# Moving the per-head rescaling of the fp16 attention operands onto the key side, with preset constant rows and single wide expansions on GpSimd

A Trainium2 kernel in raw Bass, reviewed for correctness before it was run.

## The reference

~~~python
import numpy as np
import jax
import jax.numpy as jnp
def _softmax(x, axis=-1):
    return jax.nn.softmax(x, axis=axis)
def _gelu(x):
    return jax.nn.gelu(x, approximate=True)
def _silu(x):
    return jax.nn.silu(x)
def _sigmoid(x):
    return jax.nn.sigmoid(x)
def _layernorm(x, axis=-1, eps=1e-05):
    m = jnp.mean(x, axis=axis, keepdims=True)
    v = jnp.var(x, axis=axis, keepdims=True)
    return (x - m) / jnp.sqrt(v + eps)
def _scatter_add(tgt, idx, src, axis=0):
    return tgt.at[idx].add(src)
def _segment_sum(src, seg, n):
    return jax.ops.segment_sum(src, seg, n)
kernel_name = 'mk_prb_d1_jaxref_r4_5739b7'
def setup_inputs(seed: int=0):
    np.random.seed(seed)
    _w = jnp.asarray
    def _L0_attn_setup():
        import jax, jax.numpy as jnp
        import numpy as np
        NUM_HEADS = 16
        key = jax.random.key(seed)
        k1, k2, k3 = jax.random.split(key, 3)
        B, D, N = (2, 512, 256)
        x = jax.random.normal(k1, (B, D, N), dtype=jnp.float32)
        W_qkv = jax.random.normal(k2, (N, 3 * N), dtype=jnp.float32) * (1.0 / np.sqrt(N))
        b_qkv = jax.random.normal(k3, (3 * N,), dtype=jnp.float32) * 0.01
        return {'x': x, 'W_qkv': W_qkv, 'b_qkv': b_qkv}
    _L0_attn_in = _L0_attn_setup()
    def _L0_ffn_setup():
        import jax, jax.numpy as jnp
        import numpy as np
        D_MODEL = 256
        EXPANSION = 4
        D_HIDDEN = D_MODEL * EXPANSION
        NUM_STAGES = int(np.log2(D_HIDDEN))
        def butterfly(y, weights, dim):
            lead = y.shape[:-1]
            for stage in range(weights.shape[0]):
                s = 2 ** stage
                nb = dim // (2 * s)
                yr = y.reshape(*lead, nb, 2, s)
                a = yr[..., 0, :]
                b = yr[..., 1, :]
                w = weights[stage].reshape(nb, s, 2, 2)
                na = w[..., 0, 0] * a + w[..., 0, 1] * b
                nb2 = w[..., 1, 0] * a + w[..., 1, 1] * b
                y = jnp.stack([na, nb2], axis=-2).reshape(*lead, dim)
            return y
        key = jax.random.key(seed)
        ks = jax.random.split(key, 6)
        B, S = (4, 512)
        x = jax.random.normal(ks[0], (B, S, D_MODEL), jnp.float32)
        W_exp = jax.random.normal(ks[1], (D_MODEL, D_HIDDEN), jnp.float32) * 0.02
        b_exp = jnp.zeros((D_HIDDEN,), jnp.float32)
        up_weights = jax.random.normal(ks[2], (NUM_STAGES, D_HIDDEN // 2, 2, 2), jnp.float32) * 0.02
        up_bias = jnp.zeros((D_HIDDEN,), jnp.float32)
        down_weights = jax.random.normal(ks[3], (NUM_STAGES, D_HIDDEN // 2, 2, 2), jnp.float32) * 0.02
        W_con = jax.random.normal(ks[4], (D_HIDDEN, D_MODEL), jnp.float32) * 0.02
        b_con = jnp.zeros((D_MODEL,), jnp.float32)
        down_bias = jnp.zeros((D_MODEL,), jnp.float32)
        return dict(x=x, W_exp=W_exp, b_exp=b_exp, up_weights=up_weights, up_bias=up_bias, down_weights=down_weights, W_con=W_con, b_con=b_con, down_bias=down_bias)
    _L0_ffn_in = _L0_ffn_setup()
    _d = {'L0_attn_x': _L0_attn_in['x'], 'L0_attn_W_qkv': _L0_attn_in['W_qkv'], 'L0_attn_b_qkv': _L0_attn_in['b_qkv'], 'L0_ffn_W_exp': _L0_ffn_in['W_exp'], 'L0_ffn_b_exp': _L0_ffn_in['b_exp'], 'L0_ffn_up_weights': _L0_ffn_in['up_weights'], 'L0_ffn_up_bias': _L0_ffn_in['up_bias'], 'L0_ffn_down_weights': _L0_ffn_in['down_weights'], 'L0_ffn_W_con': _L0_ffn_in['W_con'], 'L0_ffn_b_con': _L0_ffn_in['b_con'], 'L0_ffn_down_bias': _L0_ffn_in['down_bias']}
    _x0 = _d['L0_attn_x']
    _d['L0_attn_x'] = jax.random.normal(jax.random.fold_in(jax.random.key(seed), 1), (2, 4096, 256), dtype=_x0.dtype)
    del _x0
    return _d
def reference(L0_attn_x, L0_attn_W_qkv, L0_attn_b_qkv, L0_ffn_W_exp, L0_ffn_b_exp, L0_ffn_up_weights, L0_ffn_up_bias, L0_ffn_down_weights, L0_ffn_W_con, L0_ffn_b_con, L0_ffn_down_bias):
    def _L0_attn_ref(x, W_qkv, b_qkv):
        import jax, jax.numpy as jnp
        import numpy as np
        NUM_HEADS = 16
        B, D, N = x.shape
        H = NUM_HEADS
        p = N // H
        qkv = (x @ W_qkv + b_qkv).reshape(B, D, 3, H, p).transpose(2, 0, 3, 1, 4)
        q, k, v = (qkv[0], qkv[1], qkv[2])
        scores = jax.nn.softmax(jnp.einsum('bhip,bhjp->bhij', q, k), axis=-1)
        out = jnp.einsum('bhij,bhjp->bhip', scores, v)
        return out.reshape(B, D, N)
    def _L0_ffn_ref(x, W_exp, b_exp, up_weights, up_bias, down_weights, W_con, b_con, down_bias):
        import jax, jax.numpy as jnp
        import numpy as np
        D_MODEL = 256
        EXPANSION = 4
        D_HIDDEN = D_MODEL * EXPANSION
        NUM_STAGES = int(np.log2(D_HIDDEN))
        def butterfly(y, weights, dim):
            lead = y.shape[:-1]
            for stage in range(weights.shape[0]):
                s = 2 ** stage
                nb = dim // (2 * s)
                yr = y.reshape(*lead, nb, 2, s)
                a = yr[..., 0, :]
                b = yr[..., 1, :]
                w = weights[stage].reshape(nb, s, 2, 2)
                na = w[..., 0, 0] * a + w[..., 0, 1] * b
                nb2 = w[..., 1, 0] * a + w[..., 1, 1] * b
                y = jnp.stack([na, nb2], axis=-2).reshape(*lead, dim)
            return y
        h = jnp.einsum('bsd,dh->bsh', x, W_exp) + b_exp
        h = butterfly(h, up_weights, D_HIDDEN)
        h = jax.nn.gelu(h + up_bias, approximate=False)
        h = butterfly(h, down_weights, D_HIDDEN)
        y = jnp.einsum('bsh,hd->bsd', h, W_con) + b_con
        return y + down_bias
    x = L0_attn_x
    xn = _layernorm(x, axis=-1)
    x = x + _L0_attn_ref(xn, L0_attn_W_qkv, L0_attn_b_qkv) + _L0_ffn_ref(xn, L0_ffn_W_exp, L0_ffn_b_exp, L0_ffn_up_weights, L0_ffn_up_bias, L0_ffn_down_weights, L0_ffn_W_con, L0_ffn_b_con, L0_ffn_down_bias)
    return x
_drawn_inputs = setup_inputs
def setup_inputs(seed=0):
    import zlib
    import numpy as np
    out = dict(_drawn_inputs(seed))
    spreads = {'L0_ffn_b_exp': (0.0, 0.1),
     'L0_ffn_up_bias': (0.0, 0.1),
     'L0_ffn_b_con': (0.0, 0.1),
     'L0_ffn_down_bias': (0.0, 0.1)}
    factors = {'L0_attn_b_qkv': 4.322}
    for name, (base, spread) in spreads.items():
        noise = np.random.default_rng([zlib.crc32(name.encode()), seed]).standard_normal(out[name].shape)
        drawn = base * np.exp(spread * noise) if base else spread * noise
        out[name] = jnp.asarray(drawn.astype(out[name].dtype))
    for name, factor in factors.items():
        out[name] = (out[name] * factor).astype(out[name].dtype)
    return out
~~~

## The kernel before

This version passed the check below.

Parts that the change does not touch are left out, as marked.

~~~python
from contextlib import ExitStack
from itertools import accumulate
import concourse.bass as bass
from concourse import mybir
F32 = mybir.dt.float32
BF16 = mybir.dt.bfloat16
F32R = mybir.dt.float32r
F16 = mybir.dt.float16
I32 = mybir.dt.int32
ALU = mybir.AluOpType
ACT = mybir.ActivationFunctionType
AX_X = mybir.AxisListType.X
P = 128
BANK = 512
EPS = 1e-5
HEADS = 16
BOUND = 2.0 ** 15
EXPONENT_BITS = 0x7F800000
class Chain:
    def __init__(self, engine, sem, done=0):
        self.engine, self.sem, self.done = engine, sem, done
    def __call__(self, instruction):
# ... lines 23 to 25 left out
def attention_and_butterfly_ffn(nc, x, w_qkv, b_qk_columns, b_v, w_exp, b_exp, up_planes, up_bias_columns, down_planes,
                                w_con_t, b_con, down_bias, out):
    B, N, D = x.shape
    HD = D // HEADS
    KD = D // P
    TILES = B * N // P
    CT = BANK // P
    CHUNKS = TILES // CT
    HID = w_exp.shape[1]
    HT = HID // P
    STAGES = up_planes.shape[0]
    PAIRS = HID // 2
    QB = 2048
    SUPER = B * N * HEADS // QB
    QG = QB // BANK
    QT = QB // P
    KT = N // P
    PARTS = 2
    ROWS = 3 * HD
    VW = 32
    SUMMED = HD + 1
    MAX_PARTS = 2
    HALF_N = N // 2
    HALF_P = P // 2
    UNITS = KT // 2
    EXPS = QG * KT
    PIECES = N // BANK
    TILES_ALL = SUPER * QT
    UNITS_ALL = SUPER * UNITS
    TURN_TILE = 1
    AHEAD = QT + 3
    COLUMNS = PIECES - 1
    PAIRS_OF_TILE = PIECES // 2
    PAIRED = QT + TURN_TILE
    WEIGHT_OPS = 36
    LOWEST = -3.4e38
    BEFORE_PLANES = (BANK // 2 + 4 * QB + 2 * QT * COLUMNS + 2 * KT * VW + QB + HALF_N + BANK // 2 + QT * VW + QT
                     + MAX_PARTS * QT // 2 + P + QT + 2 * BANK) - (2 * BANK + 2 * HT * BANK)
    q_dram = nc.dram_tensor("q_parts", [PARTS, B * D, N], F16, kind="Internal").ap()
    k_dram = nc.dram_tensor("k_parts", [PARTS, B * D, N], F16, kind="Internal").ap()
    diff_dram = nc.dram_tensor("k_difference_parts", [PARTS, B * D, BANK], F16, kind="Internal").ap()
    v_dram = nc.dram_tensor("v_columns", [CHUNKS, P, CT, D], F32, kind="Internal").ap()
    xnt_dram = nc.dram_tensor("xn_transposed", [P, KD, B * N], F32, kind="Internal").ap()
    x_tiles = x.rearrange("b (t p) d -> p (b t) d", p=P)
    out_tiles = out.rearrange("b (t p) d -> p (b t) d", p=P)
    with ExitStack() as ctx:
        before_ffn = ctx.enter_context(ExitStack())
        def sb(name, shape, dt=F32, until=ctx):
            return until.enter_context(nc.sbuf_tensor(name, shape, dt))
        def sem(name):
            return ctx.enter_context(nc.semaphore(name))
        psum = ctx.enter_context(nc.psum_tensor("psum", [P, 8, BANK], F32))
# ... lines 78 to 127 left out
        LOADS, K_LOADS = 6, 9
        def load_q(sp, head, half, slot, halves=(0, 1)):
            rows = bass.ds(HD * head, HD)
            for lower in (HALF_P * n for n in halves):
                for first, part in enumerate((0, 0, 1)):
                    src = q_dram[part, rows, QB * half:QB * half + QB]
                    dst = q_halves[lower + HD * first:lower + HD * first + HD, slot, :]
                    sp.dma_start(dst, src).then_inc(s_q[slot], 16)
        def load_k(sp, head, slot, halves=(0, 1), difference=True):
            rows = bass.ds(HD * head, HD)
            for half in halves:
                for first, part in enumerate((0, 1, 0)):
                    src = k_dram[part, rows, HALF_N * half:HALF_N * half + HALF_N]
                    lower = HALF_P * half + HD * first
                    sp.dma_start(k_halves[lower:lower + HD, slot, :], src).then_inc(s_k[slot], 16)
            for first, part in enumerate((0, 1, 0)) if difference else ():
                lower = HALF_P + HD * first
                sp.dma_start(k_diff[slot][lower:lower + HD, :], diff_dram[part, rows, :]).then_inc(s_k[slot], 16)
        ps_xt, ps_qk, ps_v = psum[:, 0:2, :], psum[:, 2:6, :], psum[:, 6:8, :]
        s_w = sem("weights_loaded")
        s_minus = sem("minus_k_made")
        s_ident = sem("ident_made")
        s_x = [sem(f"x_loaded{n}") for n in range(2)]
        s_moments = sem("moments_done")
        s_std = sem("std_done")
        s_rstd = sem("rstd_done")
        s_nbias = sem("minus_mean_scaled")
        s_squares = sem("w_qk_and_b_qk_squared")
        s_lengths_ps = sem("lengths_summed")
        s_scales = sem("scales_chain")
        s_root = sem("lengths_done")
# ... lines 159 to 180 left out
        def from_chunk(m):
            return ps_qk[:, m, :].rearrange("p (k t) -> p t k", t=QT) if m < KD else ps_qk[:, m, :]
        def in_chunk_order(m, dst):
            return dst.rearrange("p (t k) -> p t k", t=QT) if m < KD else dst
        IDENT = 10
# ... lines 186 to 190 left out
        IN_ROW = CHUNKS // B
        DIFF_FROM, DIFF_TO = IN_ROW - 2, IN_ROW - 1
        with nc.Block() as block:
            @block.gpsimd
            def _(pool):
                nc.gpsimd.memset(ident[:, :], 0.0).then_inc(s_ident, 1)
                nc.gpsimd.memset(ident_bf[:, :], 0.0).then_inc(s_ident, 1)
                nc.gpsimd.memset(one[:, :], 1.0).then_inc(s_ident, 1)
                nc.gpsimd.memset(eps[:, :], EPS).then_inc(s_ident, 1)
                nc.gpsimd.memset(ones_sq[:, :], 1.0).then_inc(s_ident, 1)
                nc.gpsimd.memset(heads_of[:, :], 1.0).then_inc(s_ident, 1)
                pool.wait_ge(s_ident, 6)
                for m in (ident, ident_bf):
                    nc.gpsimd.affine_select(out=m[:, :], in_=m[:, :], compare_op=ALU.not_equal, fill=1.0,
                                            base=0, pattern=[[-1, P]], channel_multiplier=1).then_inc(s_ident, 1)
                nc.gpsimd.affine_select(out=heads_of[:, :], in_=heads_of[:, :], compare_op=ALU.is_ge, fill=0.0,
                                        base=0, pattern=[[-HD, P // HD]], channel_multiplier=1).then_inc(s_ident, 1)
                pool.wait_ge(s_ident, 9)
                nc.gpsimd.affine_select(out=heads_of[:, :], in_=heads_of[:, :], compare_op=ALU.is_ge, fill=0.0,
                                        base=HD - 1, pattern=[[HD, P // HD]], channel_multiplier=-1).then_inc(s_ident, 1)
                pool.wait_ge(s_ident, IDENT)
                pool.wait_ge(s_w, 16 * 5)
                nc.gpsimd.tensor_tensor(btail[:, 0, :], btail[:, 0, :], btail[:, 1, :], ALU.add).then_inc(s_res, 1)
                pool.wait_ge(s_res, 1)
                tail_bias = btail[:, 0, :].unsqueeze(1).to_broadcast([P, CT, D])
                with pool.Fori(0, CHUNKS) as c:
                    pool.wait_ge(s_xn, CT * c + CT)
                    tiles = y[:, bass.ds(CT * c, CT), :]
                    nc.gpsimd.tensor_tensor(tiles, tiles, tail_bias, ALU.add).then_inc(s_res, 1)
            @block.sync
            def _(sp):
# ... lines 222 to 231 left out
                def step(c, i, p, before, left):
# ... lines 233 to 239 left out
                    for m in range(2 * KD):
                        sp.wait_ge(s_parts, 2 * KD * c + m + 1)
                        rows = bass.ds(D * b + P * (m % KD), P)
                        dst = (q_dram if m < KD else k_dram)[:, rows, bass.ds(BANK * of_row, BANK)]
                        sp.dma_start(dst.rearrange("n r k -> r n k"), parts[:, PARTS * m:PARTS * m + PARTS, :])\
                          .then_inc(s_parts_out[m], 16)
                    if of_row == DIFF_TO:
                        for k in range(KD):
                            sp.wait_ge(s_diff_low, KD * b + k + 1)
                            rows = bass.ds(D * b + P * k, P)
                            sp.dma_start(diff_dram[:, rows, :].rearrange("n r k -> r n k"),
                                         diff_parts[:, PARTS * k:PARTS * k + PARTS, :]).then_inc(s_diff_out, 16)
                    sp.wait_ge(s_v, 2 * c + 2)
                    sp.dma_start(v_dram[c, :, :, :], v_sb[:, p, :, :]).then_inc(s_v_out[p], 16)
                    if c == IN_ROW + 1:
                        for m in range(2 * KD):
                            sp.wait_ge(s_parts_out[m], 16 * IN_ROW)
                        sp.wait_ge(s_diff_out, 16 * KD)
                    if c in (IN_ROW + 1, IN_ROW + 2):
                        load_k(sp, 0, 0, halves=(c - IN_ROW - 1,), difference=c == IN_ROW + 2)
                    if c in (IN_ROW + 3, IN_ROW + 4):
                        load_q(sp, 0, 0, 0, halves=(c - IN_ROW - 3,))
                chunk_loop(step)
            @block.scalar
            def _(act):
                def deviation(c, p):
                    act.wait_ge(s_moments, 2 * CT * c + 2 * CT)
                    nc.scalar.activation(std[:, p, :], mv[:, CT * p:CT * p + CT, 1], ACT.Sqrt, bias=eps[:, :]).then_inc(s_std, 1)
                def x_tile(c, t):
                    return y[:, bass.ds(CT * c + t, 1), :].rearrange("p o d -> p (o d)")
                def normalise(c, p):
                    act.wait_ge(s_nbias, c + 1)
# ... lines 272 to 324 left out
            def _(dve):
# ... lines 326 to 337 left out
                def scale_mean(c, p):
# ... lines 339 to 343 left out
                    nc.vector.scalar_tensor_tensor(nbias[:, p, :], mv[:, CT * p:CT * p + CT, 0], -1.0, rstd[:, p, :],
                                                   ALU.mult, ALU.mult).then_inc(s_nbias, 1)
                def low_turned(c, q):
                    if c > 1:
                        dve.wait_ge(s_v_ps, 2 * (c - 1))
                    for k in range(KD):
                        dve.wait_ge(s_xt, KD * c + k + 1)
                        nc.vector.tensor_tensor(xt_low[:, KD * q + k, :], ps_xt[:, k, :], xt_high[:, KD * q + k, :].bitcast(F32),
                                                ALU.subtract).then_inc(s_xt_low, 1)
                for c in range(2):
                    moments(c, 0, c, again=False)
# ... lines 355 to 390 left out
                def low_part(c, m):
                    dve.wait_ge(s_high, 2 * KD * c + m + 1)
                    high = in_chunk_order(m, parts[:, PARTS * m, :])
                    nc.vector.scalar_tensor_tensor(in_chunk_order(m, parts[:, PARTS * m + 1, :]), from_chunk(m),
                                                   bqk[:, m:m + 1], high, ALU.add, ALU.subtract).then_inc(s_parts, 1)
                def step(c, i, p, before, left):
                    if left > 2:
# ... lines 398 to 405 left out
                    for m in range(KD, 2 * KD):
# ... lines 407 to 410 left out
                        if of_row == DIFF_TO:
                            dve.wait_ge(s_high, 2 * KD * c + m + 1)
                            dve.wait_ge(s_kept, KD * b + k + 1)
                            nc.vector.tensor_tensor(k_kept[:, k, :], k_kept[:, k, :], ps_qk[:, m, :], ALU.subtract).then_inc(s_diff, 1)
                        low_part(c, m)
                    if of_row == DIFF_TO:
                        for k in range(KD):
                            dve.wait_ge(s_diff_high, KD * b + k + 1)
                            nc.vector.tensor_tensor(diff_parts[:, PARTS * k + 1, :], k_kept[:, k, :],
                                                    diff_parts[:, PARTS * k, :], ALU.subtract).then_inc(s_diff_low, 1)
                    if before > 1:
                        dve.wait_ge(s_v_out[p], 16 * i)
# ... lines 423 to 501 left out
        PIECE = [(1, 0), (1, 1), (0, 0), (1, 2), (0, 1), (0, 2), (1, 3), (0, 3)]
        DIFFERENCE, MERGED = 3, 6
        SCORE = [(r // 2 % 2, 2 * (r // 4) + r % 2) for r in range(2 * QG)]
        LAST_OF_HALF = [max(r for r in range(2 * QG) if SCORE[r][0] == h) for h in range(2)]
# ... lines 506 to 514 left out
        PAIR = [(1, 0), (0, 0), (1, 1), (0, 1)]
# ... lines 516 to 528 left out
                    use((n + 1, j), False)
        vector_uses, scalar_uses = list(accumulate(by_vector)), list(accumulate(by_scalar))
        def region(n):
            return psum[:, bank_of[n], :]
        def spilled(n):
            return PAIRS_OF_TILE * PAIRED + n - PAIRED + 1
        s_qx = sem("q_rows_expanded")
        s_kx = sem("k_rows_expanded")
        s_lowest = sem("maxima_preset")
        s_ones = sem("k_ones_made")
        s_ones_in = sem("k_ones_in_place")
        s_vc = [sem(f"v_cols_loaded{n}") for n in range(2)]
        s_set = sem("constants_set")
        s_region = sem("region_multiplied")
        s_region_free = sem("region_reduced")
        s_diff_ps = sem("difference_multiplied")
        s_spilled = sem("difference_rectified")
        s_fin = sem("maxima_finished")
        s_neg_in = sem("neg_rows_in_place")
        s_score = sem("scores_multiplied")
# ... lines 549 to 556 left out
        FIN = 3
# ... lines 558 to 587 left out
        LAST = UNITS_ALL - UNITS
        def turned_weights(m):
            return psum[:, 4 + m % 3, 0:D]
        def wait_for_stores(engine):
            for m in range(2 * KD):
                engine.wait_ge(s_parts_out[m], 16 * CHUNKS)
            for p in range(2):
                engine.wait_ge(s_v_out[p], 16 * CHUNKS // 2)
                engine.wait_ge(s_xt_out[p], 16 * CHUNKS // 2)
        with nc.Block() as block:
            @block.gpsimd
            def _(pool):
                q_chain, k_chain = Chain(pool, s_qx), Chain(pool, s_kx)
                def expand_q(m):
                    if m > 1:
                        pool.wait_ge(s_exp, EXPS * (m - 1))
                    pool.wait_ge(s_q[m % 2], 16 * LOADS * (m // 2 + 1))
                    head = m // 2 % HEADS
                    for lower in (0, HALF_P):
                        rows = slice(lower, lower + ROWS)
                        q_chain(nc.gpsimd.tensor_scalar(q_rows[m % 2][rows, :], q_halves[rows, m % 2, :],
                                                        unscales[rows, head:head + 1], None, ALU.mult))
                def expand_k(n):
                    if n > 1:
                        pool.wait_ge(s_exp, EXPS * 2 * (n - 1))
                    pool.wait_ge(s_k[n % 2], 16 * K_LOADS * (n // 2 + 1))
                    head = HEADS + n % HEADS
                    for lower in (0, HALF_P):
                        rows = slice(lower, lower + ROWS)
                        k_chain(nc.gpsimd.tensor_scalar(k_rows[n % 2][rows, :], k_halves[rows, n % 2, :],
                                                        unscales[rows, head:head + 1], None, ALU.mult))
                expand_k(0)
                expand_q(0)
                wait_for_stores(pool)
                nc.gpsimd.memset(probs[0:MAX_PARTS, 2, :], 1.0).then_inc(s_ones, 1)
                ones = Chain(pool, s_set)
                ones(nc.gpsimd.memset(v_cols[:, :, HD:HD + 1], 1.0))
                chain = Chain(pool, s_fold)
                chain(nc.gpsimd.memset(w_up[:, 2, :], 0.0))
                pool.dma_start(w_up[:, 0:KD, :], w_exp.rearrange("(k p) n -> p k n", p=P)).then_inc(s_wld, 16)
                pool.dma_start(w_up[0:1, 2, :], row(b_exp, 1)).then_inc(s_wld, 16)
                pool.dma_start(w_down_t[:, :, :], w_con_t.rearrange("(k p) n -> p k n", p=P)).then_inc(s_wld, 16)
                turns = [(w_up, 3, up_planes, s) for s in range(STAGES)]
                turns += [(w_down_t, KD, down_planes, s) for s in reversed(range(STAGES))]
                rows_of_turns = [(n, r) for n, turn in enumerate(turns) for r in range(turn[1])]
                mult, add = ALU.mult, ALU.add
                def load_planes(n):
                    _, _, src, s = turns[n]
                    flat = src[s].rearrange("a b k -> (a b k)")
                    pool.dma_start(planes[:, n % 2, :, :].rearrange("p a k -> p (a k)"), row(flat)).then_inc(s_plane[n % 2], 16)
                def fold_weights(k):
                    n, r = rows_of_turns[k // 6]
# ... lines 640 to 648 left out
                    if k % 6 == 0:
                        if r == 0:
                            if n + 1 < len(turns):
                                load_planes(n + 1)
                            if n == 0:
                                pool.wait_ge(s_wld, 48)
                            pool.wait_ge(s_plane[n % 2], 16 * (n // 2 + 1))
                        nc.gpsimd.tensor_tensor(tmp(0), a, plane(0, 0), mult).then_inc(s_fold, 1)
                        chain.done += 1
                    if k % 6 == 1:
                        nc.gpsimd.tensor_tensor(tmp(1), b, plane(0, 1), mult).then_inc(s_fold, 1)
                        chain.done += 1
                    if k % 6 == 2:
# ... lines 662 to 668 left out
                def scale_and_add(s):
                    pool.wait_ge(s_recip, s + 1)
                    dims = o_t[:, :, 0:HD]
                    chain(nc.gpsimd.tensor_tensor(dims, dims, recip[:, :].unsqueeze(2).to_broadcast([P, QT, HD]), ALU.mult))
                    dst = y[:, s:s + 1, :].rearrange("p o (t d) -> p (o t) d", d=HD)
                    nc.gpsimd.tensor_tensor(dst, dst, dims, ALU.add).then_inc(s_evac, 1)
                load_planes(0)
                for s in range(SUPER):
                    if s > 0:
                        pool.wait_ge(s_evac, s)
                    if s + 1 < SUPER:
                        if s % 2 == 1:
                            expand_k((s + 1) // 2)
# ... lines 682 to 684 left out
                    scale_and_add(s)
                pool.wait_ge(s_evac, SUPER)
            @block.sync
            def _(sp):
                def load_v(n, slot):
                    b, head = divmod(n, HEADS)
                    for c in range(IN_ROW):
                        src = v_dram[IN_ROW * b + c, :, :, HD * head:HD * head + HD]
                        at = KT * slot + CT * c
                        sp.dma_start(v_cols[:, at:at + CT, 0:HD], src).then_inc(s_vc[slot], 16)
                def place_neg(m):
                    sp.wait_ge(s_region_free, vector_uses[use_of["neg", m]])
                    for lower in (0, HALF_P):
                        dst = q_rows[m % 2][lower + ROWS:lower + ROWS + MAX_PARTS, :].bitcast(F32)
                        sp.dma_start(dst, neg_rows[:, :].bitcast(F32)).then_inc(s_neg_in, 16)
                wait_for_stores(sp)
                load_q(sp, 0, 1, 1)
                sp.wait_ge(s_ones, 1)
                for slot in range(2):
                    for lower in (0, HALF_P):
                        dst = k_rows[slot][lower + ROWS:lower + ROWS + MAX_PARTS, :].bitcast(F32)
                        sp.dma_start(dst, probs[0:MAX_PARTS, 2, :]).then_inc(s_ones_in, 16)
                sp.wait_ge(s_set, 1)
                load_v(0, 0)
                place_neg(0)
                for s in range(SUPER):
                    head, more = s // 2 + 1, s + 2 < SUPER
                    if s > 0:
                        sp.wait_ge(s_exp, EXPS * s)
                    if more:
                        sp.wait_ge(s_qx, 2 * (s + 1))
                        load_q(sp, head, s % 2, s % 2)
                    if more and s % 2 == 0:
                        sp.wait_ge(s_kx, 2 * head)
                        load_k(sp, head, head % 2)
                        if s > 0:
                            sp.wait_ge(s_pv, KT * s)
                        load_v(head, head % 2)
                    if s + 1 < SUPER:
                        place_neg(s + 1)
                sp.dma_start(bias_up[:, 0, :], up_bias_columns).then_inc(s_bup, 16)
                sp.wait_ge(s_neg_in, 2 * 16 * SUPER)
                sp.wait_ge(s_ones_in, 16 * 4)
                for n in range(2):
                    sp.wait_ge(s_q[n], 16 * LOADS * SUPER // 2)
                    sp.wait_ge(s_k[n], 16 * K_LOADS * SUPER // 4)
                    sp.wait_ge(s_vc[n], 16 * IN_ROW * SUPER // 4)
                def load(c, p):
                    sp.dma_start(xnt2[:, KD * p:KD * p + KD, :], xnt_dram[:, :, bass.ds(BANK * c, BANK)]).then_inc(s_xnt2[p], 16)
                sp.wait_ge(s_wu, KD)
                load(0, 0)
                load(1, 1)
# ... lines 737 to 752 left out
            def _(act):
# ... lines 754 to 760 left out
                def rectify_pair(n, i):
                    nth = PAIRS_OF_TILE * n + i
                    act.wait_ge(s_diff_ps, nth + 1)
                    if nth >= QG:
                        act.wait_ge(s_region_free, vector_uses[use_of[(nth - QG) // PAIRS_OF_TILE, "second",
                                                                      (nth - QG) % PAIRS_OF_TILE]])
                    nc.scalar.activation(probs[:, 1, BANK * (nth % QG):BANK * (nth % QG) + BANK],
                                         region(use_of[n, "apart", i]), ACT.Relu).then_inc(s_spilled, 1)
                def rectify(n):
                    act.wait_ge(s_diff_ps, spilled(n))
                    if n >= PAIRED + 2:
                        act.wait_ge(s_region_free, vector_uses[use_of[n - 2, MERGED]])
                    nc.scalar.activation(spill[:, n % 2, :], region(use_of[n, DIFFERENCE]), ACT.Relu).then_inc(s_spilled, 1)
                for n in range(PAIRED):
                    for i in range(PAIRS_OF_TILE):
                        rectify_pair(n, i)
                for n in range(PAIRED, AHEAD):
                    rectify(n)
                act.wait_ge(s_ones_in, 16 * 4)
                act.wait_ge(s_region_free, vector_uses[use_of[PAIRED - 1, "second", PAIRS_OF_TILE - 1]])
                for r in range(QG):
                    exp(0, r)
                rectify(AHEAD)
                for r in range(QG, 2 * QG):
                    exp(0, r)
                for u in range(UNITS_ALL):
                    if u + 1 < UNITS_ALL:
                        for r in range(QG):
# ... lines 789 to 808 left out
            def _(dve):
# ... lines 810 to 821 left out
                def reduce_pair(n, i):
# ... lines 823 to 826 left out
                    at = 2 * BANK + BANK // 2 * (nth % QG)
                    largest_of_pair = probs[:, 0, at:at + BANK // 2].bitcast(BF16)
                    nc.vector.tensor_tensor_reduce(largest_of_pair, region(use), probs[:, 1, BANK * (nth % QG):BANK * (nth % QG) + BANK],
                                                   1.0, LOWEST, ALU.add, ALU.max,
                                                   accum_out=maxima[:, n // QT % 2, column:column + 1]).then_inc(s_region_free, 1)
                def negate(m):
                    dve.wait_ge(s_region_free, vector_uses[use_of[(QT - 1, "second", PAIRS_OF_TILE - 1) if m == 0 else
                                                                  (QT * m + QT - 1, PIECES - 1)]])
                    nc.vector.tensor_reduce(neg_max[:, :], maxima[:, m % 2, :].rearrange("p (t r) -> p t r", t=QT),
                                            axis=AX_X, op=ALU.max, negate=True).then_inc(s_fin, 1)
                def unscale(m):
                    head = m // 2 % HEADS
                    return max_scale[:, head:head + 1]
                def high_part(m):
                    dve.wait_ge(s_fin, FIN * m + 1)
                    nc.vector.tensor_scalar(neg_parts[:, 0:QT], neg_max[:, :], unscale(m), None, ALU.mult).then_inc(s_fin, 1)
                def low_part(m):
                    dve.wait_ge(s_fin, FIN * m + 2)
                    nc.vector.scalar_tensor_tensor(neg_parts[:, QT:2 * QT], neg_max[:, :], unscale(m), neg_parts[:, 0:QT],
                                                   ALU.mult, ALU.subtract).then_inc(s_fin, 1)
                def copy_rows(m):
                    use = use_of["neg", m]
                    if m > 0:
                        dve.wait_ge(s_neg_in, 2 * 16 * m)
                    dve.wait_ge(s_region, vector_uses[use])
                    turned = region(use)[0:MAX_PARTS * QT, 0:P // 2].bitcast(BF16)
                    nc.vector.tensor_copy(neg_rows[:, :], turned).then_inc(s_region_free, 1)
                def turn(s):
                    dve.wait_ge(s_pv, KT * s + KT)
                    if s > 0:
                        dve.wait_ge(s_evac, s)
                    nc.vector.transpose(o_t[:, :, :].rearrange("p t v -> p (t v)"), ps_o).then_inc(s_o_free, 1)
                def invert(s):
                    dve.wait_ge(s_o_free, s + 1)
                    nc.vector.reciprocal(recip[:, :], o_t[:, :, HD]).then_inc(s_recip, 1)
                def split_w_up(k):
                    if k == 0:
                        dve.wait_ge(s_evac, SUPER - 2)
                        dve.wait_ge(s_score, 2 * QG * LAST)
                        dve.wait_ge(s_qx, 2 * SUPER)
                        dve.wait_ge(s_kx, SUPER)
                    nc.vector.tensor_copy(w_up_high[:, k, :], w_up[:, k, :]).then_inc(s_wu_high, 1)
                    dve.wait_ge(s_wu_high, k + 1)
                    nc.vector.tensor_tensor(w_up_low[:, k, :], w_up[:, k, :], w_up_high[:, k, :].bitcast(F32),
                                            ALU.subtract).then_inc(s_wu, 1)
                def split_w_down(m):
                    dve.wait_ge(s_wt_ps, m + 1)
                    nc.vector.tensor_copy(w_down_high[:, m, :], turned_weights(m)).then_inc(s_wt_high, 1)
                    dve.wait_ge(s_wt_high, m + 1)
                    nc.vector.tensor_tensor(w_down_low[:, m, :], turned_weights(m), w_down_high[:, m, :].bitcast(F32),
                                            ALU.subtract).then_inc(s_wt, 1)
                def add_bias():
                    dve.wait_ge(s_bup, 16)
                    dve.wait_ge(s_bias_ps, 1)
                    nc.vector.tensor_tensor(bias_up[:, 1, :], bias_up[:, 0, :], psum[:, 4, 0:HT], ALU.add).then_inc(s_bias, 1)
                def split_xn(c, i, p):
                    slot = slice(KD * p, KD * p + KD)
                    dve.wait_ge(s_xnt2[p], 16 * (i + 1))
                    nc.vector.tensor_copy(xn_high[:, slot, :], xnt2[:, slot, :]).then_inc(s_xp_high, 1)
                    dve.wait_ge(s_xp_high, c + 1)
                    nc.vector.tensor_tensor(xn_low[:, slot, :], xnt2[:, slot, :], xn_high[:, slot, :].bitcast(F32),
                                            ALU.subtract).then_inc(s_xp, 1)
                nc.vector.memset(maxima[:, :, :], LOWEST).then_inc(s_lowest, 1)
                dve.wait_ge(s_lowest, 1)
# ... lines 891 to 920 left out
                def step(c, i, p, left):
                    for m in range(HT):
                        dve.wait_ge(s_h_high, HT * c + m + 1)
                        nc.vector.tensor_tensor(hidden_low[:, m, :], gelus[:, m % 2, :], hidden_high[:, m, :].bitcast(F32),
                                                ALU.subtract).then_inc(s_h_low, 1)
                    if left > 1:
                        split_xn(c + 1, i + p, 1 - p)
                    dve.wait_ge(s_d_ps, c + 1)
                    tiles = y[:, bass.ds(CT * c, CT), :]
                    nc.vector.tensor_tensor(tiles, ps_d[:, :, 0:D], tiles, ALU.add).then_inc(s_d, 1)
                dve.wait_ge(s_evac, SUPER)
                with dve.Fori(0, CHUNKS // 2 - 1) as i:
                    for p in range(2):
# ... lines 934 to 937 left out
            def _(pe):
# ... lines 939 to 963 left out
                def piece(n, j):
# ... lines 965 to 972 left out
                    half, chunk = PIECE[j]
                    lower, at = HALF_P * half, m // 2 % 2
                    keys = k_diff[at] if j == DIFFERENCE else k_halves[:, at, BANK * chunk:BANK * chunk + BANK]
                    free_region(use_of[n, j])
                    nc.tensor.matmul(region(use_of[n, j]), q_halves[lower:lower + ROWS, m % 2, P * t:P * t + P],
                                     keys[lower:lower + ROWS, :], start=True, stop=True)\
                      .then_inc(s_diff_ps if j == DIFFERENCE else s_region, 1)
                def neg_to_rows(m):
                    use = use_of["neg", m]
                    pe.wait_ge(s_fin, FIN * (m + 1))
                    free_region(use)
                    turned = region(use)[0:MAX_PARTS * QT, 0:P // 2].bitcast(BF16)
                    nc.tensor.transpose(turned, neg_parts[:, :], ident_bf[:, :]).then_inc(s_region, 1)
                def score(u, r):
                    if u >= UNITS_ALL:
                        return
                    s, e = u // UNITS, 2 * QG * u + r
                    half, g = SCORE[r]
                    if u % UNITS == 0 and r == 0:
                        pe.wait_ge(s_qx, 2 * (s + 1))
                        pe.wait_ge(s_kx, 2 * (s // 2 + 1))
                        pe.wait_ge(s_neg_in, 2 * 16 * (s + 1))
                    if e >= 4:
                        pe.wait_ge(s_exp, e - 3)
                    lower, key = HALF_P * half, P * (u % UNITS)
                    nc.tensor.matmul(ps_s[:, r % 4, :], k_rows[s // 2 % 2][lower:lower + ROWS + MAX_PARTS, key:key + P],
                                     q_rows[s % 2][lower:lower + ROWS + MAX_PARTS, BANK * g:BANK * g + BANK],
                                     start=True, stop=True).then_inc(s_score, 1)
                def sums(u, half):
                    s, at = divmod(u, UNITS)
                    head = s // 2
                    if at == 0 and half == 0:
                        if s > 0:
                            pe.wait_ge(s_o_free, s)
                        pe.wait_ge(s_vc[head % 2], 16 * IN_ROW * (head // 2 + 1))
                    pe.wait_ge(s_exp, 2 * QG * u + LAST_OF_HALF[half] + 1)
                    for g in range(QG):
                        last = nc.tensor.matmul(ps_o[VW * g:VW * g + SUMMED, :],
                                                v_cols[:, KT * (head % 2) + UNITS * half + at, 0:SUMMED],
                                                probs[:, 2 * (u % 2) + half, BANK * g:BANK * g + BANK],
                                                start=(at == 0 and half == 0), stop=(at == UNITS - 1 and half == 1))
# ... lines 1014 to 1019 left out
                def turn_weights(m):
                    if m == 0:
                        pe.wait_ge(s_evac, SUPER - 2)
                        pe.wait_ge(s_region_free, vector_uses[use_of["neg", SUPER - 1]])
                    if m >= 3:
                        pe.wait_ge(s_wt, m - 2)
# ... lines 1026 to 1032 left out
                                                start=True, stop=True)
                    last.then_inc(s_bias_ps, 1)
                piece(PAIRED - 1, DIFFERENCE)
                for n in range(PAIRED, AHEAD):
                    if n == QT + TURN_TILE:
                        neg_to_rows(0)
                    for j in range(PIECES):
                        piece(n, j)
                    if n == AHEAD - 2:
                        pe.wait_ge(s_ones_in, 16 * 4)
                        pe.wait_ge(s_region_free, PAIRS_OF_TILE * PAIRED)
                        pe.wait_ge(s_spilled, PAIRS_OF_TILE * PAIRED)
                        for r in range(QG):
                            score(0, r)
                for r in range(QG, 2 * QG):
                    score(0, r)
                pe.wait_ge(s_set, 1)
                for u in range(UNITS_ALL):
                    n = u + AHEAD
                    if n % QT == TURN_TILE and n // QT <= SUPER:
                        neg_to_rows(n // QT - 1)
                    piece(n, 0)
# ... lines 1055 to 1090 left out
                def down(c, p, first):
                    if not first:
                        pe.wait_ge(s_d, c)
                    else:
                        pe.wait_ge(s_o_free, SUPER)
                        pe.wait_ge(s_bias, 1)
                    for m in range(HT):
# ... lines 1098 to 1108 left out
def kernel(L0_attn_x, L0_attn_W_qkv, L0_attn_b_qkv, L0_ffn_W_exp, L0_ffn_b_exp, L0_ffn_up_weights, L0_ffn_up_bias,
# ... lines 1110 to 1117 left out
    D = L0_attn_x.shape[-1]
# ... lines 1119 to 1129 left out
    for name, a in data.items():
        a = np.ascontiguousarray(a)
        arrays[f"in_{name}"] = a
        args.append(nc.dram_tensor(f"in_{name}", a.shape, mybir.dt.from_np(a.dtype), kind="ExternalInput").ap())
    shape = data["x"].shape
    out = nc.dram_tensor("out", shape, F32, kind="ExternalOutput").ap()
# ... lines 1136 to 1139 left out
~~~

## The change

The expansion of fp16 query and key parts into matmul operands is reduced to one GpSimd instruction each. Queries are copied unscaled. Keys are multiplied by the combined per-head factor `max_scale`, and this factor also reaches the two rows that multiply the negated maxima. Those rows come from presetting `k_halves` to 1.0 and `q_halves` to 0.0 once in the first block, so the separate DMAs of ones disappear. The maxima can then be split into two parts without scaling.

~~~diff
--- before.py
+++ after.py
@@ -44,8 +44,9 @@
     ROWS = 3 * HD
     VW = 32
     SUMMED = HD + 1
     MAX_PARTS = 2
+    EXPANDED = P // 2 + ROWS + MAX_PARTS
     HALF_N = N // 2
     HALF_P = P // 2
     UNITS = KT // 2
     EXPS = QG * KT
@@ -145,8 +146,9 @@
                 sp.dma_start(k_diff[slot][lower:lower + HD, :], diff_dram[part, rows, :]).then_inc(s_k[slot], 16)
         ps_xt, ps_qk, ps_v = psum[:, 0:2, :], psum[:, 2:6, :], psum[:, 6:8, :]
         s_w = sem("weights_loaded")
         s_minus = sem("minus_k_made")
+        s_preset = sem("q_and_k_halves_preset")
         s_ident = sem("ident_made")
         s_x = [sem(f"x_loaded{n}") for n in range(2)]
         s_moments = sem("moments_done")
         s_std = sem("std_done")
@@ -208,8 +210,10 @@
                 pool.wait_ge(s_ident, 9)
                 nc.gpsimd.affine_select(out=heads_of[:, :], in_=heads_of[:, :], compare_op=ALU.is_ge, fill=0.0,
                                         base=HD - 1, pattern=[[HD, P // HD]], channel_multiplier=-1).then_inc(s_ident, 1)
                 pool.wait_ge(s_ident, IDENT)
+                nc.gpsimd.memset(q_halves[:, :, :], 0.0).then_inc(s_preset, 1)
+                nc.gpsimd.memset(k_halves[:, :, :], 1.0).then_inc(s_preset, 1)
                 pool.wait_ge(s_w, 16 * 5)
                 nc.gpsimd.tensor_tensor(btail[:, 0, :], btail[:, 0, :], btail[:, 1, :], ALU.add).then_inc(s_res, 1)
                 pool.wait_ge(s_res, 1)
                 tail_bias = btail[:, 0, :].unsqueeze(1).to_broadcast([P, CT, D])
@@ -254,8 +258,9 @@
                     if c == IN_ROW + 1:
                         for m in range(2 * KD):
                             sp.wait_ge(s_parts_out[m], 16 * IN_ROW)
                         sp.wait_ge(s_diff_out, 16 * KD)
+                        sp.wait_ge(s_preset, 2)
                     if c in (IN_ROW + 1, IN_ROW + 2):
                         load_k(sp, 0, 0, halves=(c - IN_ROW - 1,), difference=c == IN_ROW + 2)
                     if c in (IN_ROW + 3, IN_ROW + 4):
                         load_q(sp, 0, 0, 0, halves=(c - IN_ROW - 3,))
@@ -534,10 +539,8 @@
             return PAIRS_OF_TILE * PAIRED + n - PAIRED + 1
         s_qx = sem("q_rows_expanded")
         s_kx = sem("k_rows_expanded")
         s_lowest = sem("maxima_preset")
-        s_ones = sem("k_ones_made")
-        s_ones_in = sem("k_ones_in_place")
         s_vc = [sem(f"v_cols_loaded{n}") for n in range(2)]
         s_set = sem("constants_set")
         s_region = sem("region_multiplied")
         s_region_free = sem("region_reduced")
@@ -596,31 +599,23 @@
                 engine.wait_ge(s_xt_out[p], 16 * CHUNKS // 2)
         with nc.Block() as block:
             @block.gpsimd
             def _(pool):
-                q_chain, k_chain = Chain(pool, s_qx), Chain(pool, s_kx)
                 def expand_q(m):
                     if m > 1:
                         pool.wait_ge(s_exp, EXPS * (m - 1))
                     pool.wait_ge(s_q[m % 2], 16 * LOADS * (m // 2 + 1))
-                    head = m // 2 % HEADS
-                    for lower in (0, HALF_P):
-                        rows = slice(lower, lower + ROWS)
-                        q_chain(nc.gpsimd.tensor_scalar(q_rows[m % 2][rows, :], q_halves[rows, m % 2, :],
-                                                        unscales[rows, head:head + 1], None, ALU.mult))
+                    nc.gpsimd.tensor_copy(q_rows[m % 2][0:EXPANDED, :], q_halves[0:EXPANDED, m % 2, :]).then_inc(s_qx, 1)
                 def expand_k(n):
                     if n > 1:
                         pool.wait_ge(s_exp, EXPS * 2 * (n - 1))
                     pool.wait_ge(s_k[n % 2], 16 * K_LOADS * (n // 2 + 1))
-                    head = HEADS + n % HEADS
-                    for lower in (0, HALF_P):
-                        rows = slice(lower, lower + ROWS)
-                        k_chain(nc.gpsimd.tensor_scalar(k_rows[n % 2][rows, :], k_halves[rows, n % 2, :],
-                                                        unscales[rows, head:head + 1], None, ALU.mult))
+                    head = n % HEADS
+                    nc.gpsimd.tensor_scalar(k_rows[n % 2][0:EXPANDED, :], k_halves[0:EXPANDED, n % 2, :],
+                                            max_scale[0:EXPANDED, head:head + 1], None, ALU.mult).then_inc(s_kx, 1)
                 expand_k(0)
                 expand_q(0)
                 wait_for_stores(pool)
-                nc.gpsimd.memset(probs[0:MAX_PARTS, 2, :], 1.0).then_inc(s_ones, 1)
                 ones = Chain(pool, s_set)
                 ones(nc.gpsimd.memset(v_cols[:, :, HD:HD + 1], 1.0))
                 chain = Chain(pool, s_fold)
                 chain(nc.gpsimd.memset(w_up[:, 2, :], 0.0))
@@ -693,39 +688,34 @@
                         at = KT * slot + CT * c
                         sp.dma_start(v_cols[:, at:at + CT, 0:HD], src).then_inc(s_vc[slot], 16)
                 def place_neg(m):
                     sp.wait_ge(s_region_free, vector_uses[use_of["neg", m]])
+                    sp.wait_ge(s_qx, m + 1)
                     for lower in (0, HALF_P):
                         dst = q_rows[m % 2][lower + ROWS:lower + ROWS + MAX_PARTS, :].bitcast(F32)
                         sp.dma_start(dst, neg_rows[:, :].bitcast(F32)).then_inc(s_neg_in, 16)
                 wait_for_stores(sp)
                 load_q(sp, 0, 1, 1)
-                sp.wait_ge(s_ones, 1)
-                for slot in range(2):
-                    for lower in (0, HALF_P):
-                        dst = k_rows[slot][lower + ROWS:lower + ROWS + MAX_PARTS, :].bitcast(F32)
-                        sp.dma_start(dst, probs[0:MAX_PARTS, 2, :]).then_inc(s_ones_in, 16)
                 sp.wait_ge(s_set, 1)
                 load_v(0, 0)
                 place_neg(0)
                 for s in range(SUPER):
                     head, more = s // 2 + 1, s + 2 < SUPER
                     if s > 0:
                         sp.wait_ge(s_exp, EXPS * s)
                     if more:
-                        sp.wait_ge(s_qx, 2 * (s + 1))
+                        sp.wait_ge(s_qx, s + 1)
                         load_q(sp, head, s % 2, s % 2)
                     if more and s % 2 == 0:
-                        sp.wait_ge(s_kx, 2 * head)
+                        sp.wait_ge(s_kx, head)
                         load_k(sp, head, head % 2)
                         if s > 0:
                             sp.wait_ge(s_pv, KT * s)
                         load_v(head, head % 2)
                     if s + 1 < SUPER:
                         place_neg(s + 1)
                 sp.dma_start(bias_up[:, 0, :], up_bias_columns).then_inc(s_bup, 16)
                 sp.wait_ge(s_neg_in, 2 * 16 * SUPER)
-                sp.wait_ge(s_ones_in, 16 * 4)
                 for n in range(2):
                     sp.wait_ge(s_q[n], 16 * LOADS * SUPER // 2)
                     sp.wait_ge(s_k[n], 16 * K_LOADS * SUPER // 4)
                     sp.wait_ge(s_vc[n], 16 * IN_ROW * SUPER // 4)
@@ -775,9 +765,8 @@
                     for i in range(PAIRS_OF_TILE):
                         rectify_pair(n, i)
                 for n in range(PAIRED, AHEAD):
                     rectify(n)
-                act.wait_ge(s_ones_in, 16 * 4)
                 act.wait_ge(s_region_free, vector_uses[use_of[PAIRED - 1, "second", PAIRS_OF_TILE - 1]])
                 for r in range(QG):
                     exp(0, r)
                 rectify(AHEAD)
@@ -833,18 +822,14 @@
                     dve.wait_ge(s_region_free, vector_uses[use_of[(QT - 1, "second", PAIRS_OF_TILE - 1) if m == 0 else
                                                                   (QT * m + QT - 1, PIECES - 1)]])
                     nc.vector.tensor_reduce(neg_max[:, :], maxima[:, m % 2, :].rearrange("p (t r) -> p t r", t=QT),
                                             axis=AX_X, op=ALU.max, negate=True).then_inc(s_fin, 1)
-                def unscale(m):
-                    head = m // 2 % HEADS
-                    return max_scale[:, head:head + 1]
                 def high_part(m):
                     dve.wait_ge(s_fin, FIN * m + 1)
-                    nc.vector.tensor_scalar(neg_parts[:, 0:QT], neg_max[:, :], unscale(m), None, ALU.mult).then_inc(s_fin, 1)
+                    nc.vector.tensor_copy(neg_parts[:, 0:QT], neg_max[:, :]).then_inc(s_fin, 1)
                 def low_part(m):
                     dve.wait_ge(s_fin, FIN * m + 2)
-                    nc.vector.scalar_tensor_tensor(neg_parts[:, QT:2 * QT], neg_max[:, :], unscale(m), neg_parts[:, 0:QT],
-                                                   ALU.mult, ALU.subtract).then_inc(s_fin, 1)
+                    nc.vector.tensor_tensor(neg_parts[:, QT:2 * QT], neg_max[:, :], neg_parts[:, 0:QT], ALU.subtract).then_inc(s_fin, 1)
                 def copy_rows(m):
                     use = use_of["neg", m]
                     if m > 0:
                         dve.wait_ge(s_neg_in, 2 * 16 * m)
@@ -862,10 +847,10 @@
                 def split_w_up(k):
                     if k == 0:
                         dve.wait_ge(s_evac, SUPER - 2)
                         dve.wait_ge(s_score, 2 * QG * LAST)
-                        dve.wait_ge(s_qx, 2 * SUPER)
-                        dve.wait_ge(s_kx, SUPER)
+                        dve.wait_ge(s_qx, SUPER)
+                        dve.wait_ge(s_kx, SUPER // 2)
                     nc.vector.tensor_copy(w_up_high[:, k, :], w_up[:, k, :]).then_inc(s_wu_high, 1)
                     dve.wait_ge(s_wu_high, k + 1)
                     nc.vector.tensor_tensor(w_up_low[:, k, :], w_up[:, k, :], w_up_high[:, k, :].bitcast(F32),
                                             ALU.subtract).then_inc(s_wu, 1)
@@ -988,10 +973,10 @@
                         return
                     s, e = u // UNITS, 2 * QG * u + r
                     half, g = SCORE[r]
                     if u % UNITS == 0 and r == 0:
-                        pe.wait_ge(s_qx, 2 * (s + 1))
-                        pe.wait_ge(s_kx, 2 * (s // 2 + 1))
+                        pe.wait_ge(s_qx, s + 1)
+                        pe.wait_ge(s_kx, s // 2 + 1)
                         pe.wait_ge(s_neg_in, 2 * 16 * (s + 1))
                     if e >= 4:
                         pe.wait_ge(s_exp, e - 3)
                     lower, key = HALF_P * half, P * (u % UNITS)
@@ -1038,9 +1023,8 @@
                         neg_to_rows(0)
                     for j in range(PIECES):
                         piece(n, j)
                     if n == AHEAD - 2:
-                        pe.wait_ge(s_ones_in, 16 * 4)
                         pe.wait_ge(s_region_free, PAIRS_OF_TILE * PAIRED)
                         pe.wait_ge(s_spilled, PAIRS_OF_TILE * PAIRED)
                         for r in range(QG):
                             score(0, r)
~~~

## The check

The check is the build for the chip, then a run in the instruction-level simulator with its race detector on. The run must end, and the outputs must be finite and agree with the reference within bounds. The ways it can end:

A. it passes
B. a data race: two accesses to the same memory (SBUF, PSUM or DRAM) that nothing orders, a PSUM bank conflict among them
C. a semaphore race: a wait that different increments can meet, or an increment or clear that is not ordered with a wait and can change what the wait sees
D. deadlock or hang: instructions wait on each other for ever, whether the build finds the cycle, the simulator stops, or the run times out
E. NaN or inf turns up in an output or on the way
F. wrong values: finite, but they differ from the reference by more than the check allows
G. a read of memory that was never written or still holds another tile's data, or an access out of bounds
H. the build refuses the kernel: no space, an operand or instruction that the hardware rules do not allow, or a check of the builder such as low-precision accumulation
I. the chip stops the program with an error

## The review, before the run

**Algebra.** The old score was (q·uq)·(k·uk) + 1·(neg·`max_scale`). The new one is q·(k·`max_scale`) + neg·`max_scale`. `max_scale` was already read on all 128 partitions by `high_part`, so `max_scale[0:EXPANDED, head:head + 1]` holds one value per head. `n % HEADS` equals the old `m // 2 % HEADS`. An error in the maximum is constant per query and cancels in the softmax. `neg_parts` must be bf16, since it is transposed with `ident_bf`, so larger raw maxima do not overflow.

**Shapes.** EXPANDED = 64 + 48 + 2 = 114. The score matmul reads partitions 0–49 and 64–113, all inside it. Loads write only 0–47 and 64–111, so the preset rows 48–49 and 112–113 survive every reload.

**Uninitialised rows.** Both memsets cover all partitions and both slots.

**Memset against loads and expansions.** SP executes `sp.wait_ge(s_preset, 2)` at c = 9, before its first `load_k`; `load_q` follows at c = 11. Pool's own read of the preset rows is ordered through `s_k[0]` and `s_q[0]`, whose DMAs follow that wait.

**Maxima rows of `q_rows`.** `expand_q(m)` now writes zeros where `place_neg(m)` writes later. `sp.wait_ge(s_qx, m + 1)` orders the two. In the other direction, `place_neg(m-2)` is followed by PE's `s_neg_in` wait, the scores, the exps and Pool's `s_exp` wait at `EXPS * (m - 1)`. That path is closed for m ≥ 2.

**Counts.** SUPER = 64. `expand_q` runs 64 times with one increment each, and `expand_k` runs 32 times.
- `load_q` waits `s + 1`, half of the old `2 * (s + 1)`.
- `load_k` waits `head`, half of `2 * head`.
- `score` waits `s + 1` and `s // 2 + 1`.
- `split_w_up` waits 64 and 32.
- `s_fin` still gets three increments per m.

**Dropped Chain calls.** Pool never reads `q_rows` or `k_rows`. The next write to the same slot waits on `s_exp`, which follows PE's reads.

**Dropped `s_ones_in`.** It protected `probs[0:2, 2, :]`, which no DMA reads now. It may also have kept the exps behind the phase-one stores, if `probs` shares their memory. That order survives: SP issues `place_neg(0)` after `wait_for_stores(sp)`, PE's first score waits `s_neg_in`, and exp follows the score. The ones rows now arrive with `s_kx`.

**Deadlock.** `place_neg(s+1)` now needs `expand_q(s+1)`. That needs the exps of supers up to s-1, the pool's `scale_and_add(s-1)`, and loads SP issued one iteration earlier (for m = 1, before the loop). Score super s+1 already needed the same `s_qx` value. `copy_rows(m)` needs `place_neg(m-1)`, which PE already needed to start super m-1. For m = 0 and m = 1 no exp is awaited. No new cycle appears.

**Vector split.** `tensor_copy` to bf16 and `tensor_tensor` subtract keep the `s_fin` waits; the transpose and copy order is unchanged.

**Build.** GpSimd already converted these fp16 tiles in `tensor_scalar`, and a `tensor_copy` with the same operands asks nothing new. All visible uses of `s_ones` and `s_ones_in` are gone.

**Least trust.** The early memset of the whole `q_halves` and `k_halves` runs while phase one is starting. Slot 1 was formerly untouched until the second block, and the allocations are not shown. If a phase-one scratch were a view of either tensor, this would be a race or corruption. Each is indexed as one tensor and slot 0 is filled during phase one, so whole-tensor reservation is the likely layout. `max_scale` must also be finished in the first block, because Pool now reads it at once; the `scales_chain` semaphore there suggests it is.

Chances: A 80%, B 7%, C 1%, D 3%, E 1%, F 4%, G 1%, H 2%, I 1%.

Forecast: A

## The result

The version passed the check. It also gave the right result on a Trainium2 chip.

## Why

The change moves a per-head factor and puts constant rows into buffers that DMAs refill. It holds because the new writes are ordered before the loads, the overlapping write of `q_rows` has its own wait, and all visible counts changed together. No run with a part left out is shown, so what is said below about leaving a part out was not run.

**Preset rows.** The expansions read partitions 0 to 113 (`EXPANDED` = 64 + 48 + 2). The loads write only 0–47 and 64–111. Rows 48–63 and 112–113 therefore depend on the two memsets. A reload never touches those rows, so one preset serves every head. Without it, the expansions would have read bytes that no visible line wrote.

**Memset before load.** Pool increments `s_preset` twice. SP executes `sp.wait_ge(s_preset, 2)` at c = 9 (`IN_ROW` is 8), ahead of its first `load_k`. All later loads follow on SP. The expansions wait on `s_k` or `s_q`, which those loads increment; the waits of PE's `piece` are among the lines left out. Without the wait, nothing visible would have kept a whole-tensor memset and a load apart.

**Zero rows against maxima rows.** Before, expansion and `place_neg` wrote different partitions of `q_rows`. Now `expand_q(m)` also writes zeros on the maxima rows. `sp.wait_ge(s_qx, m + 1)` puts the DMA second. The wait in the SP loop, `sp.wait_ge(s_qx, s + 1)`, covers only `expand_q(s)`, while the same iteration calls `place_neg(s + 1)`. So the wait inside `place_neg` is not redundant. Without it the zeros could have erased the maxima.

In the other direction, `expand_q(m)` for m > 1 waits for `EXPS * (m - 1)`. Those exps follow scores that waited for `s_neg_in` of `place_neg(m - 2)`.

**No cycle.** `place_neg(s + 1)` waits for `expand_q(s + 1)`. That needs the exps up to super s − 1 and a load that SP issued one iteration earlier, or before the loop for m = 1. If the call stands in Pool's iteration s, it also follows `scale_and_add(s - 1)` and, for odd s, may follow `expand_k((s + 1) // 2)`, whose load SP also issued one iteration earlier. None of these lies behind the waiting SP instruction.

**Counts.** SUPER is 64. `expand_k` runs for n = 0 and, at odd s from 1 to 61, for n = 1 to 31, which makes 32 increments and matches `SUPER // 2`. The `s_qx` and `s_kx` waits in SP, PE and `split_w_up` are halved. One forgotten `2 *` could have asked for a value that is never reached.

**Arithmetic.** The key rows and their ones are both multiplied by `max_scale`, so the maxima are scaled once, inside the matmul. Had `high_part` and `low_part` kept their factor, it would have been applied twice. The product is stored in 4-byte elements: `probs[:, 0, at:at + BANK // 2].bitcast(BF16)` is paired with a region of BANK columns, so `probs` has 4-byte elements. The removed DMA copied QB such values into `k_rows[...].bitcast(F32)`, which makes `k_rows` 4-byte too. Width alone does not exclude rounding: the cast to F32 suggests a type other than F32, such as F32R, and `split_w_up` subtracts a tensor cast the same way to recover what a copy into it lost. `EXPONENT_BITS` hints at power-of-two factors, whose products would keep their mantissa, but the lines that build `max_scale` are left out.

**Removed waits.** On the scalar engine `s_ones_in` kept the exps from overwriting the source of the ones DMAs, and on PE it kept the scores from reading the ones rows before they arrived. That source and those DMAs are gone, and the ones rows now arrive with the expansion that `s_kx` counts. The order after the phase-one stores remains through `wait_for_stores(sp)`, `place_neg(0)`, `s_neg_in` and the scores.

The evidence does not settle how `max_scale` is built, where the `expand_q(s + 1)` call stands, or how the buffers are allocated. Those lines are left out. The pass shows only that they agree with the change.

## On a chip

A simulator pass is no proof for silicon; the Trainium skill (GPSIMD Engine Reference) says that consecutive Pool instructions do not synchronise the GpSimd cores. In the code each expansion reads and writes the same partitions, so no core needs another core's output there, and the right result on the chip agrees with that. The rest of the question of order rests on the pass with the race detector on and on that chip result.

## The review in hindsight

The forecast was right. The step that decided it was the one on the maxima rows: it saw that "`expand_q(m)` now writes zeros where `place_neg(m)` writes later" and closed both directions with `sp.wait_ge(s_qx, m + 1)` and the `s_exp` wait. The count of 64 and 32 increments and the search for a new cycle behind `place_neg(s + 1)` closed the next two risks.

One real gap is small. Beyond the exact algebra, the numerics were argued for the maxima only, by range and by cancellation in the softmax. Scaling moved wholly onto the keys, and a rounding of `k * max_scale` would not cancel. The review did not ask what width `k_rows` has. The `.bitcast(F32)` of the removed ones DMA and the indexing of `probs` show that it is 4 bytes, which does not by itself exclude rounding; the pass shows that whatever rounding there is stays within the bounds.

The doubt about the memsets' memory was fairly held open, since the allocations are left out.

## What to carry to other kernels

When a wide instruction replaces several narrow ones, list the partitions it newly reads and newly writes. Each new read needs a value whose write is ordered before the read (and before the loads too, where that write also covers the rows the loads fill) and that reloads leave alone or restore, and each new write needs an order against whoever else reads or writes those rows. When increments per step change, recount every wait on that semaphore on all engines, the ones at the end of the loop included. When a scale factor moves to another operand, check that every term of the sum gets it exactly once and that the type in which the scaled operand is stored keeps the product precisely enough; the element width alone does not show that.
